# A change to a kernel

A Trainium2 kernel in raw Bass. Each change is traced through the code before it is run; then its result is given, and at the end why.

## The inputs

From the reference program:

~~~python
kernel_name = 'mk_dlrm_tower_d1_rec_r8_1a6e3d'
~~~

The reference program's inputs, by name, type and shape:

~~~text
r_dense_x: float32 [2048, 128]
ids: int32 [2048, 26]
tbl_0: float32 [1250, 128]
tbl_1: float32 [1250, 128]
tbl_2: float32 [1000, 128]
tbl_3: float32 [1000, 128]
tbl_4: float32 [1000, 128]
tbl_5: float32 [1000, 128]
tbl_6: float32 [1250, 128]
tbl_7: float32 [125000, 128]
tbl_8: float32 [12500, 128]
tbl_9: float32 [1000, 128]
tbl_10: float32 [1250, 128]
tbl_11: float32 [12500, 128]
tbl_12: float32 [1000, 128]
tbl_13: float32 [1250, 128]
tbl_14: float32 [12500, 128]
tbl_15: float32 [1250, 128]
tbl_16: float32 [12500, 128]
tbl_17: float32 [1000, 128]
tbl_18: float32 [12500, 128]
tbl_19: float32 [12500, 128]
tbl_20: float32 [12500, 128]
tbl_21: float32 [1000, 128]
tbl_22: float32 [1250, 128]
tbl_23: float32 [1250, 128]
tbl_24: float32 [1000, 128]
tbl_25: float32 [1000, 128]
W_top1: float32 [479, 512]
b_top1: float32 [512]
W_top2: float32 [512, 256]
b_top2: float32 [256]
W_top3: float32 [256, 1]
~~~

## The kernel

This version passes the check below. Parts that the changes do not touch are left out, as marked.

~~~python
import concourse.bass as bass
from concourse import mybir
from contextlib import ExitStack
import math
def diagonals(features):
    wide = features - 1
    half = wide // 2
    short = (half - 1) // 3
    split = 2 * short + 1
    first = [1, short + 1, split + 1]
    rest = [(half + 1, 0, half), (split, 0, half), (split, half, half)]
    return [[(n * wide, first[c] + n, 0, wide) for n in range(short)] + [(short * wide, *rest[c])] for c in range(3)]
def pairs(features):
    out = []
    for chunk in diagonals(features):
        for _, d, first, rows in chunk:
            for i in range(first, first + rows):
                a, b = i, i + d
                if b >= features:
                    a, b = i + 1, b - features
                out.append((min(a, b), max(a, b)))
    return out
def dlrm_tower_kernel(nc, x_t, ids_g, ids_h, gathered, held, often, w1, b1, w2, b2, w3, out):
# ... lines 24 to 27 left out
    ALU = mybir.AluOpType
    ACT = mybir.ActivationFunctionType
    UC = x_t.shape[1]
    UNITS, NH = ids_h.shape[0], ids_h.shape[1] // UC - 1
    D = gathered[0].shape[1]
    B = UNITS * UC
    NG = len(gathered)
    F = NG + 1 + NH
    DENSE = F - 1
    EXTRA = NH
    TILE = 128
    UNIT = UC // TILE
    S = 4
    SIDES = 2
    PAIR = S // SIDES
    FP = -(-F // 4) * 4
    M = PAIR * FP
    SIDE = 128 // SIDES
    FR = F + 1
    ROWS_UP = SIDE * (SIDES - 1) + M
    BANK = 512
    GB = 8
    BATCHES = UC // S // GB
    HALF = BATCHES // UNIT
    GROUPS = UC // S
    PAIRS = F * (F - 1) // 2
    ZC = 3
    ZR = PAIRS // ZC
    CHUNKS = diagonals(F)
    H1, H2 = w1.shape[1], w2.shape[1]
    N1, N2 = H1 // 128, H2 // 128
    HR = held.shape[0]
    HC = held.shape[1] // (NH * D)
    EC = often.shape[1] // D
    PC = 4
    PIECES = HC // PC
    SLOTS = NH + 1
    PER_ROW = 2
    AHEAD = 2
    DIRECT = 2
    BANKS = [(f, min(4, NG - f)) for f in range(0, NG, 4)]
    NB = len(BANKS)
    RING = 3
    GRING = 2
    HOTS = 4
    OFTEN = EXTRA_UNITS
    assert UNIT == 2 and N1 == 4 and N2 == 2 and NH % PER_ROW == 0
    assert ZC * ZR == PAIRS and HR == 128 and PC * PIECES == HC and GB * M <= BANK and FR <= FP
    assert min(OFTEN, default=2) >= 1
    def is_last(j):
        return j == UNITS - 1
    def merged(*spans):
        at = [(start + (end - start) * (n + 0.5) / len(steps), m, n, step)
              for m, (steps, start, end) in enumerate(spans) for n, step in enumerate(steps)]
        return [step for *_, step in sorted(at)]
    HELD_BACK = [("l1", n) for n in range(N1)] + [("l2", n) for n in range(N2)]
    def tables_of(i):
        return list(range(NH)) + ([EXTRA] if i in OFTEN else [])
    def pieces_of(o):
        chunks = EC if o == EXTRA else HC
        return [(c, min(PC, chunks - c)) for c in range(0, chunks, PC)]
    def bank_count(i, w):
        first, count = BANKS[w]
        return count - 1 if i in OFTEN and first + count == NG else count
    def hot_steps(o):
        return [("hot", (o, q)) for q in range(len(pieces_of(o)))]
    def steps(i):
        later, last = i > 0, is_last(i)
        rows = [("rows", w) for w in range(UNIT * NB)]
# ... lines 97 to 101 left out
        l2 = [("l2", n) for n in range(N2)] + [("weigh", 0)] if whole else []
# ... lines 103 to 105 left out
        after = {o: [] for o in tables}
# ... lines 107 to 131 left out
    def closes_bank(o):
        return o % 2 == 1 or o == EXTRA
# ... lines 134 to 137 left out
        for kind, k in plan[i]:
# ... lines 139 to 151 left out
    def pieces_by(i):
        return sum(len(pieces_of(o)) for u in range(i) for o in tables_of(u))
    def last_piece(i, o):
        return hot_nth[i, o, len(pieces_of(o)) - 1]
    ctx = ExitStack()
    with ctx:
        placed_at = {}
        def sb(name, shape, dt):
            placed_at[name] = -(-nc.sbuf_base // 32) * 32
            return ctx.enter_context(nc.sbuf_tensor(name, shape, dt))
        def sem(name):
            return ctx.enter_context(nc.semaphore(name))
        gram = sb("gram", [ROWS_UP, PAIR, F, GROUPS], fp32)
        z_h = sb("z_h", [ZR, ZC, UC], f32r)
        z_l = sb("z_l", [ZR, ZC, UC], f32r)
        h1_h = sb("h1_h", [128, N1, UC], f32r)
        h1_x = sb("h1_x", [128, 2, UC], fp32)
        h2 = nc.alloc_sbuf_tensor_at("h2", [128, N2, UC], fp32, offset=placed_at["z_h"])
        y = nc.alloc_sbuf_tensor_at("y", [1, UC], fp32, offset=placed_at["h1_x"])
        def raw_and_low(name, shape, raw_shape=None, raw_name=None):
            low = sb(name, shape, f32r)
            return nc.alloc_sbuf_tensor_at(raw_name or name[:-1] + "raw", raw_shape or shape, fp32,
                                           offset=placed_at[name]), low
        idx = sb("idx", [128, B // TILE, NG], i32)
        emb = sb("emb", [128, UNIT, NG, D], fp32)
        z_raw, h1_l = raw_and_low("h1_l", [128, N1, UC], [ZR, ZC, UC], "z_raw")
        dense = sb("dense", [128, UC], fp32)
        ident = sb("ident", [128, 128], fp32)
        row_ids = sb("row_ids", [HR, HC + EC], i32)
        ids_row = sb("ids_row", [128, SLOTS, UC], i32)
        hot = sb("hot", [HR, HOTS, PC, UC], f32r)
        late = {}
        late_at = placed_at["hot"]
        for name, shape, dt in (("z_raw", [ZR, ZC, UC], fp32), ("z_h", [ZR, ZC, UC], f32r), ("z_l", [ZR, ZC, UC], f32r),
                                ("den_h", [128, S, GROUPS], f32r), ("den_l", [128, S, GROUPS], f32r),
                                ("weigh", [128, 2, UC], fp32), ("y", [1, UC], fp32)):
            late[name] = nc.alloc_sbuf_tensor_at("late_" + name, shape, dt, offset=late_at)
            late_at += 4 * math.prod(shape[1:])
        assert late_at <= placed_at["hot"] + 4 * HOTS * PC * UC
        held_h = sb("held_h", [HR, NH, HC, D], f32r)
        held_raw, held_l = raw_and_low("held_l", [HR, NH, HC, D])
        if OFTEN:
            often_h = sb("often_h", [HR, EC, D], f32r)
            often_raw, often_l = raw_and_low("often_l", [HR, EC, D])
        feat = sb("feat", [128, UC, FP], fp32)
        den_h = sb("den_h", [128, S, GROUPS], f32r)
        den_l = sb("den_l", [128, S, GROUPS], f32r)
        w1z_h = sb("w1z_h", [ZR, ZC, H1], f32r)
        w1z_raw, w1z_l = raw_and_low("w1z_l", [ZR, ZC, H1])
        w1d_h = sb("w1d_h", [128, H1], f32r)
        w1d_raw, w1d_l = raw_and_low("w1d_l", [128, H1])
        w2_h = sb("w2_h", [128, N1, H2], f32r)
        w2_raw, w2_l = raw_and_low("w2_l", [128, N1, H2])
        w3_sb = sb("w3_sb", [128, N2], fp32)
        ones = sb("ones", [128, 1], fp32)
        b1_sb = sb("b1_sb", [128, N1], fp32)
        b2_sb = sb("b2_sb", [128, N2], fp32)
        weight_parts = [tuple(w[:, c, :] for w in (w1z_raw, w1z_h, w1z_l)) for c in range(ZC)]
        weight_parts += [tuple(w[:] for w in (w1d_raw, w1d_h, w1d_l))]
        weight_parts += [tuple(w[:, c:c + 2, :] for w in (w2_raw, w2_h, w2_l)) for c in range(0, N1, 2)]
        NW = len(weight_parts)
        products_dram = nc.dram_tensor("products_dram", [2, S, FR, F, GROUPS], fp32)
        def ps(name, shape):
            return ctx.enter_context(nc.psum_tensor(name, shape, fp32))
# ... lines 216 to 227 left out
        weights_in = sem("weights_in")
        small_in = sem("small_in")
# ... lines 230 to 248 left out
        dense_high = sem("dense_high")
        dense_low = sem("dense_low")
        z_in = [sem(f"z_in{c}") for c in range(ZC)]
        z_high = sem("z_high")
        z_low = sem("z_low")
        l1_done = sem("l1_done")
        h1_full = sem("h1_full")
        h1_high = sem("h1_high")
        h1_low = sem("h1_low")
        l2_done = sem("l2_done")
        h2_made = sem("h2_made")
        first_weighed = sem("first_weighed")
        weighed = sem("weighed")
        l3_done = sem("l3_done")
        y_made = sem("y_made")
        y_out = sem("y_out")
        block = ctx.enter_context(nc.Block())
        def reached(eng, s, value):
            if value > 0:
                eng.wait_ge(s, value)
        def copied_out(eng, i, *bank):
            eng.wait_ge(act_out, copy_nth[i, *bank] + 1)
        last_bank = {("l1", 0): (ps_feat, 0), ("l1", 1): (ps_feat, 1), ("l1", 2): (ps_feat, 2), ("l1", 3): (ps_gram, 0),
                     ("l2", 0): (ps_gram, 1), ("l2", 1): (ps_mix, 1), ("l3", 0): (ps_rows, 0)}
        mix = {("l1", 0): 0, ("l1", 1): 1, ("l1", 2): 0, ("l1", 3): 1, ("l2", 0): 0, ("l2", 1): 1, ("l3", 0): 0}
        def bank_of(j, kind, k):
            bank, slot = last_bank[kind, k] if is_last(j) else (ps_mix, mix[kind, k])
            return bank[:, slot, 0:UC]
        def products_out(eng, nth):
            reached(eng, gram_act, nth + 1)
        def products_copy(i, b):
            src = ps_gram[0:ROWS_UP, (i * BATCHES + b) % GRING, 0:GB * M].rearrange("p (g s f) -> p s f g", g=GB, f=FP)[:, :, 0:F, :]
            return gram[:, :, :, b * GB:(b + 1) * GB], src
        def slot_of(i, bank):
            return ring_nth[i, *bank] % RING
        def feature_bank(i, kind, k):
            if kind == "rows":
                h, first, n = k // NB, BANKS[k % NB][0], bank_count(i, k % NB)
                src = ps_feat[:, slot_of(i, (kind, k)), 0:n * TILE].rearrange("d (f b) -> d b f", f=n)
                return src, slice(first, first + n), slice(h * TILE, (h + 1) * TILE)
            if kind == "held" and 2 * k == EXTRA:
                return ps_feat[:, slot_of(i, (kind, k)), 0:UC].unsqueeze(2), slice(NG - 1, NG), slice(0, UC)
            if kind == "held":
                src = ps_feat[:, slot_of(i, (kind, k)), 0:2 * UC].rearrange("d (f b) -> d b f", f=2)
                return src, slice(NG + 2 * k, NG + 2 * k + 2), slice(0, UC)
            return dense[:].unsqueeze(2), slice(DENSE, DENSE + 1), slice(0, UC)
        def z_of(j):
            return (late["z_raw"], late["z_h"], late["z_l"]) if is_last(j) else (z_raw, z_h, z_l)
        def dense_of(j):
            return (late["den_h"], late["den_l"]) if is_last(j) else (den_h, den_l)
        def weigh_of(j):
            return late["weigh"] if j == UNITS - 2 else h1_x
        def y_of(j):
            return late["y"] if j == UNITS - 2 else y
        def dense_cols():
            return dense[:].rearrange("d (g s) -> d s g", s=S)
        def load_table(eng, o):
            eng.dma_start(held_raw[:, o, :, :], held[:, o * HC * D:(o + 1) * HC * D].rearrange("p (c d) -> p c d", c=HC)
                          ).then_inc(held_in[o], 16)
        def store_products(eng, i, which):
            for s in which:
                side, within = divmod(s, PAIR)
                row = side * SIDE + within * FP
                eng.dma_start(products_dram[i % 2, s, :, :, :], gram[row:row + FR, within, :, :]).then_inc(gram_stored, 16)
        def load_pairs(eng, i, which):
            for c, chunk in enumerate(CHUNKS):
                for p, d, row, rows in chunk[which]:
                    at = (i % 2) * S * FR * F * GROUPS + (row * (F + 1) + d) * GROUPS
                    eng.dma_start(z_of(i)[0][p:p + rows, c, :],
                                  bass.AP(products_dram, at, [[(F + 1) * GROUPS, rows], [FR * F * GROUPS, S], [1, GROUPS]])
                                  ).then_inc(z_in[c], 16)
        @block.sync
        def _(sp):
            def weights():
                for c in range(ZC):
                    sp.dma_start(w1z_raw[:, c, :], w1[c * ZR:(c + 1) * ZR, :]).then_inc(weights_in, 16)
                sp.dma_start(w1d_raw[:], w1[PAIRS:PAIRS + D, :]).then_inc(weights_in, 16)
                sp.dma_start(w2_raw[:], w2.rearrange("(c p) n -> p c n", p=128)).then_inc(weights_in, 16)
                sp.dma_start(w3_sb[:], w3[:, :]).then_inc(small_in, 16)
                sp.dma_start(b1_sb[:], b1[:, :]).then_inc(small_in, 16)
                sp.dma_start(b2_sb[:], b2[:, :]).then_inc(small_in, 16)
            def load_dense(i):
                reached(sp, dense_low, i)
                sp.dma_start(dense[:], x_t[i * D:(i + 1) * D, :]).then_inc(dense_in, 16)
            def load_ids_rows(i, p):
                first, end = p * PER_ROW, min((p + 1) * PER_ROW, SLOTS)
                users = [u for u in range(i) if end - 1 in tables_of(u)]
                if users:
                    sp.wait_ge(hot_made, last_piece(users[-1], end - 1) + 1)
                sp.dma_start(ids_row[:, first:end, :].rearrange("q o b -> q (o b)"),
                             ids_h[i:i + 1, first * UC:end * UC].to_broadcast([128, (end - first) * UC])
                             ).then_inc(ids_row_in[p], 16)
            def products_through_dram(i):
                sp.wait_ge(gram_act, (i + 1) * BATCHES)
                store_products(sp, i, range(S // 2) if is_last(i) else range(S))
                sp.wait_ge(gram_stored, (i + 1) * S * 16)
                if is_last(i):
                    sp.wait_ge(hot_used, len(hot_nth))
                else:
                    reached(sp, l2_done, i * N2)
                load_pairs(sp, i, slice(0, 3) if is_last(i) else slice(None))
            def store_y(j):
                sp.wait_ge(y_made, j + 1)
                sp.dma_start(out[:, j * UC:(j + 1) * UC], y_of(j)[:]).then_inc(y_out, 16)
            sp.dma_start(idx[:, 0:UNIT, :], ids_g[:, 0:UNIT, :]).then_inc(first_ids_in, 16)
            load_ids_rows(0, 0)
            sp.wait_ge(held_in[0], 16)
            for o in range(AHEAD, NH):
                if o % PER_ROW == 0:
                    load_ids_rows(0, o // PER_ROW)
                load_table(sp, o)
                if o == AHEAD:
                    sp.dma_start(idx[:, UNIT:, :], ids_g[:, UNIT:, :]).then_inc(other_ids_in, 16)
            load_dense(0)
            for i in range(UNITS):
                if i == 0:
                    weights()
                    if OFTEN:
                        sp.dma_start(often_raw[:], often.rearrange("p (c d) -> p c d", c=EC)).then_inc(often_in, 16)
                if not is_last(i):
                    for p in range(NH // PER_ROW):
                        load_ids_rows(i + 1, p)
                    if i + 1 in OFTEN:
                        load_ids_rows(i + 1, NH // PER_ROW)
                    load_dense(i + 1)
                if i > 0 and not is_last(i):
                    store_y(i - 1)
                products_through_dram(i)
            store_y(UNITS - 2)
            store_y(UNITS - 1)
            sp.wait_ge(y_out, 16 * UNITS)
        @block.gpsimd
        def _(pool):
            nc.gpsimd.iota(row_ids[:, 0:HC], pattern=[[1, HC]], base=0, channel_multiplier=HC).then_inc(numbered, 1)
            nc.gpsimd.iota(row_ids[:, HC:], pattern=[[1, EC]], base=0, channel_multiplier=EC).then_inc(numbered, 1)
            pool.wait_ge(cleared, 1)
            nc.gpsimd.affine_select(out=ident[:], in_=ident[:], compare_op=ALU.not_equal, fill=1.0, base=0,
                                    pattern=[[-1, 128]], channel_multiplier=1).then_inc(numbered, 1)
            def gather(i):
                for h in range(UNIT):
                    for w, (first, _) in enumerate(BANKS):
                        count = bank_count(i, w)
                        reached(pool, rows_full, (i - 1) * UNIT * NB + h * NB + w + 1)
                        for f in range(first, first + count):
                            table = gathered[f]
                            pool.indirect_dma_start(
                                emb[:, h, f, :], None, table,
                                bass.IndirectOffsetOnAxis(
                                    ap=idx[:, i * UNIT + h, f:f + 1].bitcast(u32), axis=0),
                            ).then_inc(rows_in[h][w], 16)
            pool.wait_ge(first_ids_in, 16)
            gather(0)
            pool.wait_ge(other_ids_in, 16)
            for i in range(1, UNITS):
                gather(i)
        @block.tensor
        def _(pe):
            def bank_free(i, bank):
                nth = ring_nth[i, *bank] - RING
                if nth >= 0:
                    copied_out(pe, *ring_bank[nth])
            def rows(i, k):
                h, w = k // NB, k % NB
                first, count = BANKS[w][0], bank_count(i, w)
                bank_free(i, ("rows", k))
                pe.wait_ge(rows_in[h][w], 16 * sum(bank_count(u, w) for u in range(i + 1)))
                for f in range(count):
                    ins = nc.tensor.transpose(ps_feat[:, slot_of(i, ("rows", k)), f * TILE:(f + 1) * TILE],
                                              emb[:, h, first + f, :], ident[:])
                ins.then_inc(rows_full, 1)
            def table(i, o):
                if o % 2 == 0:
                    bank_free(i, ("held", o // 2))
                if o == EXTRA:
                    if i == min(OFTEN):
                        pe.wait_ge(often_split, 1)
                    high, low = often_h, often_l
                else:
                    if i == 0:
                        pe.wait_ge(held_split, o + 1)
                    high, low = held_h[:, o, :, :], held_l[:, o, :, :]
                dst = ps_feat[:, slot_of(i, ("held", o // 2)), (o % 2) * UC:(o % 2 + 1) * UC]
                pieces = pieces_of(o)
                for q, (first, count) in enumerate(pieces):
                    n = hot_nth[i, o, q]
                    pe.wait_ge(hot_made, n + 1)
                    for c in range(count):
                        moving = hot[:, n % HOTS, c, :]
# ... lines 437 to 440 left out
            def products(i, b):
                if b % HALF == 0:
                    if i == 0:
                        pe.wait_ge(held_split, NH)
                    h = b // HALF
                    pe.wait_ge(act_out, max(n for (u, kind, k), n in copy_nth.items()
                                            if u == i and (kind != "rows" or k // NB <= h)) + 1)
                nth = i * BATCHES + b
                products_out(pe, nth - GRING)
                for g in range(GB):
                    for side in range(SIDES):
                        b0 = (b * GB + g) * S + side * PAIR
                        two = feat[:, b0:b0 + PAIR, :].rearrange("d s f -> d (s f)")
                        ins = nc.tensor.matmul(ps_gram[side * SIDE:side * SIDE + M, nth % GRING, g * M:(g + 1) * M],
                                               two, two, start=True, stop=True)
                ins.then_inc(gram_done, 1)
            def three(w_high, w_low, v_high, v_low):
                return [(w_high, v_high), (w_high, v_low), (w_low, v_high)]
            def l2_terms(k, c):
                n = slice(k * 128, (k + 1) * 128)
                return three(w2_h[:, c, n], w2_l[:, c, n], h1_h[:, c, :], h1_l[:, c, :])
            def l1_chunk(j, k, c):
                n = slice(k * 128, (k + 1) * 128)
                if c == 0:
                    terms = three(w1d_h[:, n], w1d_l[:, n], *(part[:, :, :] for part in dense_of(j)))
                else:
                    terms = three(w1z_h[:, c - 1, n], w1z_l[:, c - 1, n], *(part[:, c - 1, :] for part in z_of(j)[1:]))
                for m, term in enumerate(terms):
                    ins = nc.tensor.matmul(bank_of(j, "l1", k), *term, start=c == 0 and m == 0,
                                           stop=c == ZC and m == 2)
                if c == ZC:
                    ins.then_inc(l1_done, 1)
            def mix_free(j, kind, k):
                if kind == "l1" and k == 0:
                    reached(pe, y_made, j)
                elif kind == "l1" and k == 1:
                    reached(pe, h2_made, j * N2)
                elif kind == "l1":
                    pe.wait_ge(h1_high, j * N1 + k - 1)
                elif kind == "l2":
                    pe.wait_ge(h1_high, j * N1 + 3 + k)
                else:
                    pe.wait_ge(h2_made, j * N2 + 1)
            def later(j, kind, k):
                if not is_last(j):
                    mix_free(j, kind, k)
                if kind == "l1":
                    if k == 0:
                        pe.wait_ge(dense_low, j + 1)
                        pe.wait_ge(w_split, NW)
                    for c in range(ZC + 1):
                        if k == 0 and c > 0:
                            pe.wait_ge(z_low, j * ZC + c)
                        l1_chunk(j, k, c)
                elif kind == "l2":
                    for c in range(N1 - 1):
                        if k == 0:
                            pe.wait_ge(h1_low, j * N1 + c + 1)
                        for m, term in enumerate(l2_terms(k, c)):
                            nc.tensor.matmul(bank_of(j, "l2", k), *term, start=c == 0 and m == 0, stop=False)
                    if k == N2 - 1:
                        pe.wait_ge(h1_low, (j + 1) * N1)
                        for other in range(N2):
                            for m, term in enumerate(l2_terms(other, N1 - 1)):
                                ins = nc.tensor.matmul(bank_of(j, "l2", other), *term, start=False, stop=m == 2)
                            ins.then_inc(l2_done, 1)
                elif kind == "l3" and is_last(j):
                    o = bank_of(j, kind, k)
                    for c in range(N2):
                        pe.wait_ge(h2_made, j * N2 + c + 1)
                        ins = nc.tensor.matmul(o[0:1, :], w3_sb[:, c:c + 1], h2[:, c, :], start=c == 0, stop=c == N2 - 1)
                    ins.then_inc(l3_done, 1)
                elif kind == "l3":
                    pe.wait_ge(weighed, j + 1)
                    nc.tensor.matmul(bank_of(j, kind, k)[0:1, :], ones[:], weigh_of(j)[:, 1, :], start=True, stop=True
                                     ).then_inc(l3_done, 1)
            def unit(i):
                for kind, k in plan[i]:
                    if kind == "rows":
                        rows(i, k)
                    elif kind == "held":
                        table(i, k)
                    elif kind == "gram":
                        products(i, k)
                    elif kind in ("l1", "l2", "l3"):
                        later(i - 1, kind, k)
            pe.wait_ge(numbered, 3)
            pe.wait_ge(cleared, 4)
            unit(0)
            pe.wait_ge(small_in, 48)
            for i in range(1, UNITS):
                unit(i)
            j = UNITS - 1
            for kind, k in HELD_BACK:
                later(j - 1, kind, k)
            products_out(pe, (j + 1) * BATCHES - 1)
            products_out(pe, (j + 1) * BATCHES - 2)
            pe.wait_ge(dense_low, j + 1)
            for n in range(N1):
                l1_chunk(j, n, 0)
            for c in range(ZC):
                pe.wait_ge(z_low, j * ZC + c + 1)
                for n in range(N1):
                    l1_chunk(j, n, c + 1)
            later(j - 1, "l3", 0)
            pe.wait_ge(h2_made, j * N2)
            for n in range(N2):
                later(j, "l2", n)
            later(j, "l3", 0)
        @block.scalar
        def _(act):
            def table_raw(o):
                if o - 2 >= DIRECT:
                    act.wait_ge(held_split, o - 1)
                act.wait_ge(held_in[o], 16)
                nc.scalar.copy(ps_raw[o % 2], held_raw[:, o, :, :].rearrange("p c d -> p (c d)")).then_inc(raw_copied, 1)
            def table_high(o):
                act.wait_ge(held_in[o], 16)
                nc.scalar.copy(held_h[:, o, :, :], held_raw[:, o, :, :]).then_inc(held_high, 1)
            def weights_high(n):
                if n == 0:
                    act.wait_ge(weights_in, 16 * (ZC + 2))
                raw, high, _ = weight_parts[n]
                nc.scalar.copy(high, raw).then_inc(w_high, 1)
            def features(i, kind, k):
                if kind == "dense":
                    act.wait_ge(dense_in, 16 * (i + 1))
                    reached(act, gram_done, i * BATCHES)
                elif kind == "rows":
                    act.wait_ge(rows_full, i * UNIT * NB + k + 1)
                else:
                    act.wait_ge(hot_used, last_piece(i, min(2 * k + 1, EXTRA)) + 1)
                src, f, b = feature_bank(i, kind, k)
                nc.scalar.copy(feat[:, b, f], src).then_inc(act_out, 1)
            def dense_part(i):
                if is_last(i):
                    act.wait_ge(hot_used, len(hot_nth))
                else:
                    reached(act, l1_done, i * N1)
                nc.scalar.copy(dense_of(i)[0][:], dense_cols()).then_inc(dense_high, 1)
            def products(i, b):
                if b < 2:
                    reached(act, gram_stored, i * S * 16)
                act.wait_ge(gram_done, i * BATCHES + b + 1)
                nc.scalar.copy(*products_copy(i, b)).then_inc(gram_act, 1)
            def later(j, kind, k):
                if kind == "z":
                    act.wait_ge(z_in[k], 16 * len(CHUNKS[k]) * (j + 1))
                    if not is_last(j):
                        reached(act, l1_done, j * N1)
                        reached(act, weighed, j)
                    raw, high, _ = z_of(j)
                    nc.scalar.copy(high[:, k, :], raw[:, k, :]).then_inc(z_high, 1)
                elif kind == "l1":
                    act.wait_ge(h1_full, j * N1 + k + 1)
                    nc.scalar.activation(h1_h[:, k, :], bank_of(j, kind, k), ACT.Relu, bias=b1_sb[:, k:k + 1]
                                         ).then_inc(h1_high, 1)
                elif kind == "l2" and k == N2 - 1:
                    for n in range(N2):
                        act.wait_ge(l2_done, j * N2 + n + 1)
                        nc.scalar.activation(h2[:, n, :], bank_of(j, "l2", n), ACT.Relu,
                                             bias=b2_sb[:, n:n + 1]).then_inc(h2_made, 1)
            def unit(i):
                for kind, k in plan[i]:
                    if kind in ("rows", "dense"):
                        features(i, kind, k)
                    elif kind == "held" and closes_bank(k):
                        features(i, kind, k // 2)
                    elif kind == "gram":
                        products(i, k)
                    elif kind == "weights":
                        for n in range(NW):
                            weights_high(n)
                        if OFTEN:
                            act.wait_ge(often_in, 16)
                            nc.scalar.copy(often_h[:], often_raw[:]).then_inc(often_high, 1)
                    elif kind == "parts":
                        dense_part(i)
                    elif kind in ("z", "l1", "l2"):
                        later(i - 1, kind, k)
                    elif kind == "hot" and k[1] == 0 and i == 0 and k[0] + 1 < NH:
                        table_high(k[0] + 1)
                        table_raw(k[0] + 1)
            for o in range(AHEAD):
                load_table(act, o)
            act.wait_ge(cleared, 3)
            nc.scalar.copy(h1_x[:, 1, 0:1], ones[:])
            for o in range(3):
                table_high(o)
                if o >= DIRECT:
                    table_raw(o)
            unit(0)
            act.wait_ge(small_in, 48)
            for i in range(1, UNITS):
                unit(i)
            act.wait_ge(gram_act, UNITS * BATCHES)
            store_products(act, UNITS - 1, range(S // 2, S))
            for kind, k in HELD_BACK:
                if kind == "l1":
                    later(UNITS - 2, kind, k)
            act.wait_ge(gram_stored, UNITS * S * 16)
            load_pairs(act, UNITS - 1, slice(3, None))
            later(UNITS - 2, "l2", N2 - 1)
# ... lines 644 to 649 left out
        def _(dve):
            nc.vector.memset(ident[:], 0.0).then_inc(cleared, 1)
            nc.vector.memset(ones[:], 1.0).then_inc(cleared, 1)
            nc.vector.memset(ps_gram[:], 0.0).then_inc(cleared, 1)
            nc.vector.memset(feat[:, :, F:FP], 0.0).then_inc(cleared, 1)
            def table_low(o):
                dve.wait_ge(held_high, o + 1)
                if o < DIRECT:
                    nc.vector.tensor_tensor(held_l[:, o, :, :], held_raw[:, o, :, :], held_h[:, o, :, :].bitcast(fp32),
                                            ALU.subtract).then_inc(held_split, 1)
                else:
                    dve.wait_ge(raw_copied, o - DIRECT + 1)
                    nc.vector.tensor_tensor(held_l[:, o, :, :].rearrange("p c d -> p (c d)"), ps_raw[o % 2],
                                            held_h[:, o, :, :].rearrange("p c d -> p (c d)").bitcast(fp32),
                                            ALU.subtract).then_inc(held_split, 1)
            def weights_low(n):
                dve.wait_ge(w_high, n + 1)
                raw, high, low = weight_parts[n]
                nc.vector.tensor_tensor(low, raw, high.bitcast(fp32), ALU.subtract).then_inc(w_split, 1)
            def one_hot(i, o, q):
                n = hot_nth[i, o, q]
                first, count = pieces_of(o)[q]
                if q == 0:
                    p = o // PER_ROW
                    loads = sum(end in tables_of(u) for u in range(i + 1) for end in [min(p * PER_ROW + 1, EXTRA)])
                    dve.wait_ge(ids_row_in[p], 16 * loads)
                reached(dve, hot_used, n - HOTS + 1)
                number = (HC if o == EXTRA else 0) + first
                nc.vector.tensor_tensor(hot[:, n % HOTS, 0:count, :],
                                        bass.AP(ids_row, o * UC, [[SLOTS * UC, HR], [0, count], [1, UC]]),
                                        row_nums[:, number:number + count].unsqueeze(2).to_broadcast([HR, count, UC]),
                                        ALU.is_equal).then_inc(hot_made, 1)
            def dense_part(i):
                dve.wait_ge(dense_high, i + 1)
                high, low = dense_of(i)
                nc.vector.tensor_tensor(low[:], dense_cols(), high[:].bitcast(fp32), ALU.subtract
                                        ).then_inc(dense_low, 1)
            def weigh(j):
                dve.wait_ge(h2_made, (j + 1) * N2)
                to = weigh_of(j)
                nc.vector.tensor_scalar(to[:, 0, :], h2[:, 0, :], w3_sb[:, 0:1], None, ALU.mult
                                        ).then_inc(first_weighed, 1)
                dve.wait_ge(first_weighed, j + 1)
                nc.vector.scalar_tensor_tensor(to[:, 1, :], h2[:, 1, :], w3_sb[:, 1:2], to[:, 0, :],
                                               ALU.mult, ALU.add).then_inc(weighed, 1)
            def h1_lower(j, k):
                dve.wait_ge(h1_high, j * N1 + k + 1)
                dve.wait_ge(h1_full, j * N1 + k + 1)
                nc.vector.tensor_tensor(h1_l[:, k, :], h1_x[:, k % 2, :], h1_h[:, k, :].bitcast(fp32),
                                        ALU.subtract).then_inc(h1_low, 1)
            def later(j, kind, k):
                if kind == "z":
                    dve.wait_ge(z_high, j * ZC + k + 1)
                    raw, high, low = z_of(j)
                    nc.vector.tensor_tensor(low[:, k, :], raw[:, k, :], high[:, k, :].bitcast(fp32),
                                            ALU.subtract).then_inc(z_low, 1)
                elif kind == "l1":
                    dve.wait_ge(l1_done, j * N1 + k + 1)
                    if k == 0:
                        reached(dve, y_out, 16 * min(j, UNITS - 2))
                    if k >= 2:
                        dve.wait_ge(h1_low, j * N1 + k - 1)
                    nc.vector.tensor_scalar(h1_x[:, k % 2, :], bank_of(j, kind, k), b1_sb[:, k:k + 1], 0.0, ALU.add, ALU.max
                                            ).then_inc(h1_full, 1)
                    if k >= 1:
                        h1_lower(j, k - 1)
                    if k == N1 - 1:
                        h1_lower(j, k)
                elif kind == "weigh":
                    dve.wait_ge(h1_low, (j + 1) * N1)
                    weigh(j)
                elif kind == "l3":
                    dve.wait_ge(l3_done, j + 1)
                    nc.vector.tensor_copy(y_of(j)[:].rearrange("o (g s) -> o s g", s=S),
                                          bank_of(j, kind, k)[0:1, :].rearrange("o (s g) -> o s g", s=S)).then_inc(y_made, 1)
            def unit(i):
                for kind, k in plan[i]:
                    if kind == "hot":
                        if i == 0 and k[1] == 0:
                            table_low(k[0])
                        one_hot(i, *k)
                    elif kind == "next hot":
                        if not is_last(i):
                            one_hot(i + 1, *k)
                    elif kind == "weights low":
                        if OFTEN:
                            dve.wait_ge(often_high, 1)
                            nc.vector.tensor_tensor(often_l[:], often_raw[:], often_h[:].bitcast(fp32), ALU.subtract
                                                    ).then_inc(often_split, 1)
                        for n in range(NW):
                            weights_low(n)
                    elif kind == "parts":
                        dense_part(i)
                    elif kind in ("z", "l1", "weigh", "l3"):
                        later(i - 1, kind, k)
            dve.wait_ge(numbered, 2)
            nc.vector.tensor_copy(row_nums, row_ids[:]).then_inc(rows_numbered, 1)
            dve.wait_ge(rows_numbered, 1)
            for o in range(2):
                for q in range(PIECES):
                    one_hot(0, o, q)
                table_low(o)
            unit(0)
            dve.wait_ge(small_in, 48)
            for i in range(1, UNITS):
                unit(i)
            for kind, k in HELD_BACK:
                if kind == "l1":
                    later(UNITS - 2, kind, k)
            for c in range(ZC):
                later(UNITS - 1, "z", c)
            later(UNITS - 2, "weigh", 0)
            for n in range(N1):
                later(UNITS - 1, "l1", n)
            later(UNITS - 2, "l3", 0)
            later(UNITS - 1, "l3", 0)
SAMPLES = 256
HELD = 10
EXTRA_UNITS = (1, 3, 5, 7)
def kernel(**inputs):
    import numpy as _np
# ... lines 771 to 773 left out
    lay = {name: _np.asarray(a) for name, a in inputs.items()}
# ... lines 775 to 789 left out
    short = -fewest % 128
    lay["often"] = _np.pad(lay[f"tbl_{often}"], ((0, -lay[f"tbl_{often}"].shape[0] % 128), (0, 0))).reshape(128, -1)
    lay["held"] = _np.concatenate([_np.pad(lay.pop(f"tbl_{t}"), ((0, short), (0, 0))).reshape(128, -1) for t in held], 1)
    lay["ids"] = lay["ids"][:, gathered].reshape(-1, 128, len(gathered)).transpose(1, 0, 2)
    dim = lay["r_dense_x"].shape[1]
    lay["dense_t"] = lay.pop("r_dense_x").reshape(-1, SAMPLES, dim).transpose(0, 2, 1).reshape(-1, SAMPLES)
    for name in ("b_top1", "b_top2", "W_top3"):
        lay[name] = lay[name].reshape(-1, 128).T
    nc = _bacc.Bacc("TRN2", target_bir_lowering=False, num_devices=1, dynamic_dma_scratch_size=4096)
    arrays, ap = {}, {}
    for name, a in lay.items():
        a = _np.ascontiguousarray(a)
        arrays[f"in_{name}"] = a
        ap[name] = nc.dram_tensor(f"in_{name}", a.shape, _mybir.dt.from_np(a.dtype), kind="ExternalInput").ap()
    rows = lay["ids_h"].shape[0] * SAMPLES
    out = nc.dram_tensor("out_y", (1, rows), _mybir.dt.float32, kind="ExternalOutput").ap()
# ... lines 806 to 811 left out
~~~

## The check

Each version is built for the chip and then run in the instruction-level simulator with its race detector on. The run must end, and the outputs must be finite and agree with the reference within bounds. A version can fail by a data race, a semaphore race, a deadlock, NaN or inf, wrong values, a read of memory that it has not written, or a refusal by the build. The simulator fills memory that was never written with NaN and refuses most reads of bytes that still belong to an earlier tile.

## Change 1, to the kernel above

~~~diff
--- before.py
+++ after.py
@@ -162,8 +162,8 @@
         def sem(name):
             return ctx.enter_context(nc.semaphore(name))
         gram = sb("gram", [ROWS_UP, PAIR, F, GROUPS], fp32)
-        z_h = sb("z_h", [ZR, ZC, UC], f32r)
-        z_l = sb("z_l", [ZR, ZC, UC], f32r)
+        z_h = sb("z_h", [ZR + 1, ZC, UC], f32r)
+        z_l = sb("z_l", [ZR + 1, ZC, UC], f32r)
         h1_h = sb("h1_h", [128, N1, UC], f32r)
         h1_x = sb("h1_x", [128, 2, UC], fp32)
         h2 = nc.alloc_sbuf_tensor_at("h2", [128, N2, UC], fp32, offset=placed_at["z_h"])
@@ -182,7 +182,7 @@
         hot = sb("hot", [HR, HOTS, PC, UC], f32r)
         late = {}
         late_at = placed_at["hot"]
-        for name, shape, dt in (("z_raw", [ZR, ZC, UC], fp32), ("z_h", [ZR, ZC, UC], f32r), ("z_l", [ZR, ZC, UC], f32r),
+        for name, shape, dt in (("z_raw", [ZR, ZC, UC], fp32), ("z_h", [ZR + 1, ZC, UC], f32r), ("z_l", [ZR + 1, ZC, UC], f32r),
                                 ("den_h", [128, S, GROUPS], f32r), ("den_l", [128, S, GROUPS], f32r),
                                 ("weigh", [128, 2, UC], fp32), ("y", [1, UC], fp32)):
             late[name] = nc.alloc_sbuf_tensor_at("late_" + name, shape, dt, offset=late_at)
@@ -196,17 +196,17 @@
         feat = sb("feat", [128, UC, FP], fp32)
         den_h = sb("den_h", [128, S, GROUPS], f32r)
         den_l = sb("den_l", [128, S, GROUPS], f32r)
-        w1z_h = sb("w1z_h", [ZR, ZC, H1], f32r)
-        w1z_raw, w1z_l = raw_and_low("w1z_l", [ZR, ZC, H1])
+        w1z_h = sb("w1z_h", [ZR + 1, ZC, H1], f32r)
+        w1z_raw, w1z_l = raw_and_low("w1z_l", [ZR + 1, ZC, H1])
         w1d_h = sb("w1d_h", [128, H1], f32r)
         w1d_raw, w1d_l = raw_and_low("w1d_l", [128, H1])
         w2_h = sb("w2_h", [128, N1, H2], f32r)
         w2_raw, w2_l = raw_and_low("w2_l", [128, N1, H2])
         w3_sb = sb("w3_sb", [128, N2], fp32)
         ones = sb("ones", [128, 1], fp32)
-        b1_sb = sb("b1_sb", [128, N1], fp32)
         b2_sb = sb("b2_sb", [128, N2], fp32)
-        weight_parts = [tuple(w[:, c, :] for w in (w1z_raw, w1z_h, w1z_l)) for c in range(ZC)]
+        z_rows = [ZR + (c == ZC - 1) for c in range(ZC)]
+        weight_parts = [tuple(w[0:z_rows[c], c, :] for w in (w1z_raw, w1z_h, w1z_l)) for c in range(ZC)]
         weight_parts += [tuple(w[:] for w in (w1d_raw, w1d_h, w1d_l))]
         weight_parts += [tuple(w[:, c:c + 2, :] for w in (w2_raw, w2_h, w2_l)) for c in range(0, N1, 2)]
         NW = len(weight_parts)
@@ -252,11 +252,12 @@
         z_high = sem("z_high")
         z_low = sem("z_low")
         l1_done = sem("l1_done")
-        h1_full = sem("h1_full")
+        bias_row = sem("bias_row")
         h1_high = sem("h1_high")
         h1_low = sem("h1_low")
         l2_done = sem("l2_done")
         h2_made = sem("h2_made")
+        h2_last = sem("h2_last")
         first_weighed = sem("first_weighed")
         weighed = sem("weighed")
         l3_done = sem("l3_done")
@@ -321,11 +322,11 @@
         def _(sp):
             def weights():
                 for c in range(ZC):
-                    sp.dma_start(w1z_raw[:, c, :], w1[c * ZR:(c + 1) * ZR, :]).then_inc(weights_in, 16)
+                    sp.dma_start(w1z_raw[0:ZR, c, :], w1[c * ZR:(c + 1) * ZR, :]).then_inc(weights_in, 16)
+                sp.dma_start(w1z_raw[ZR:ZR + 1, ZC - 1, :], b1[:, :]).then_inc(weights_in, 16)
                 sp.dma_start(w1d_raw[:], w1[PAIRS:PAIRS + D, :]).then_inc(weights_in, 16)
                 sp.dma_start(w2_raw[:], w2.rearrange("(c p) n -> p c n", p=128)).then_inc(weights_in, 16)
                 sp.dma_start(w3_sb[:], w3[:, :]).then_inc(small_in, 16)
-                sp.dma_start(b1_sb[:], b1[:, :]).then_inc(small_in, 16)
                 sp.dma_start(b2_sb[:], b2[:, :]).then_inc(small_in, 16)
             def load_dense(i):
                 reached(sp, dense_low, i)
@@ -464,7 +465,9 @@
                 if c == 0:
                     terms = three(w1d_h[:, n], w1d_l[:, n], *(part[:, :, :] for part in dense_of(j)))
                 else:
-                    terms = three(w1z_h[:, c - 1, n], w1z_l[:, c - 1, n], *(part[:, c - 1, :] for part in z_of(j)[1:]))
+                    rows = slice(0, z_rows[c - 1])
+                    terms = three(w1z_h[rows, c - 1, n], w1z_l[rows, c - 1, n],
+                                  *(part[rows, c - 1, :] for part in z_of(j)[1:]))
                 for m, term in enumerate(terms):
                     ins = nc.tensor.matmul(bank_of(j, "l1", k), *term, start=c == 0 and m == 0,
                                            stop=c == ZC and m == 2)
@@ -476,9 +479,9 @@
                 elif kind == "l1" and k == 1:
                     reached(pe, h2_made, j * N2)
                 elif kind == "l1":
-                    pe.wait_ge(h1_high, j * N1 + k - 1)
+                    pe.wait_ge(h1_low, j * N1 + k - 1)
                 elif kind == "l2":
-                    pe.wait_ge(h1_high, j * N1 + 3 + k)
+                    pe.wait_ge(h1_low, j * N1 + 3 + k)
                 else:
                     pe.wait_ge(h2_made, j * N2 + 1)
             def later(j, kind, k):
@@ -488,6 +491,7 @@
                     if k == 0:
                         pe.wait_ge(dense_low, j + 1)
                         pe.wait_ge(w_split, NW)
+                        pe.wait_ge(bias_row, 2)
                     for c in range(ZC + 1):
                         if k == 0 and c > 0:
                             pe.wait_ge(z_low, j * ZC + c)
@@ -507,7 +511,10 @@
                 elif kind == "l3" and is_last(j):
                     o = bank_of(j, kind, k)
                     for c in range(N2):
-                        pe.wait_ge(h2_made, j * N2 + c + 1)
+                        if c == 0:
+                            pe.wait_ge(h2_made, j * N2 + 1)
+                        else:
+                            pe.wait_ge(h2_last, 1)
                         ins = nc.tensor.matmul(o[0:1, :], w3_sb[:, c:c + 1], h2[:, c, :], start=c == 0, stop=c == N2 - 1)
                     ins.then_inc(l3_done, 1)
                 elif kind == "l3":
@@ -527,7 +534,7 @@
             pe.wait_ge(numbered, 3)
             pe.wait_ge(cleared, 4)
             unit(0)
-            pe.wait_ge(small_in, 48)
+            pe.wait_ge(small_in, 32)
             for i in range(1, UNITS):
                 unit(i)
             j = UNITS - 1
@@ -559,7 +566,7 @@
                 nc.scalar.copy(held_h[:, o, :, :], held_raw[:, o, :, :]).then_inc(held_high, 1)
             def weights_high(n):
                 if n == 0:
-                    act.wait_ge(weights_in, 16 * (ZC + 2))
+                    act.wait_ge(weights_in, 16 * (ZC + 3))
                 raw, high, _ = weight_parts[n]
                 nc.scalar.copy(high, raw).then_inc(w_high, 1)
             def features(i, kind, k):
@@ -572,12 +579,17 @@
                     act.wait_ge(hot_used, last_piece(i, min(2 * k + 1, EXTRA)) + 1)
                 src, f, b = feature_bank(i, kind, k)
                 nc.scalar.copy(feat[:, b, f], src).then_inc(act_out, 1)
+            def bias_ones(j):
+                nc.scalar.copy(z_of(j)[1][96:ZR + 1, ZC - 1, :], ones[96:ZR + 1, :].to_broadcast([ZR + 1 - 96, UC])
+                               ).then_inc(bias_row, 1)
             def dense_part(i):
                 if is_last(i):
                     act.wait_ge(hot_used, len(hot_nth))
                 else:
                     reached(act, l1_done, i * N1)
                 nc.scalar.copy(dense_of(i)[0][:], dense_cols()).then_inc(dense_high, 1)
+                if is_last(i):
+                    bias_ones(i)
             def products(i, b):
                 if b < 2:
                     reached(act, gram_stored, i * S * 16)
@@ -590,13 +602,12 @@
                         reached(act, l1_done, j * N1)
                         reached(act, weighed, j)
                     raw, high, _ = z_of(j)
-                    nc.scalar.copy(high[:, k, :], raw[:, k, :]).then_inc(z_high, 1)
+                    nc.scalar.copy(high[0:ZR, k, :], raw[:, k, :]).then_inc(z_high, 1)
                 elif kind == "l1":
-                    act.wait_ge(h1_full, j * N1 + k + 1)
-                    nc.scalar.activation(h1_h[:, k, :], bank_of(j, kind, k), ACT.Relu, bias=b1_sb[:, k:k + 1]
-                                         ).then_inc(h1_high, 1)
+                    act.wait_ge(l1_done, j * N1 + k + 1)
+                    nc.scalar.activation(h1_h[:, k, :], bank_of(j, kind, k), ACT.Relu).then_inc(h1_high, 1)
                 elif kind == "l2" and k == N2 - 1:
-                    for n in range(N2):
+                    for n in range(1 if is_last(j) else N2):
                         act.wait_ge(l2_done, j * N2 + n + 1)
                         nc.scalar.activation(h2[:, n, :], bank_of(j, "l2", n), ACT.Relu,
                                              bias=b2_sb[:, n:n + 1]).then_inc(h2_made, 1)
@@ -625,12 +636,13 @@
                 load_table(act, o)
             act.wait_ge(cleared, 3)
             nc.scalar.copy(h1_x[:, 1, 0:1], ones[:])
+            bias_ones(0)
             for o in range(3):
                 table_high(o)
                 if o >= DIRECT:
                     table_raw(o)
             unit(0)
-            act.wait_ge(small_in, 48)
+            act.wait_ge(small_in, 32)
             for i in range(1, UNITS):
                 unit(i)
             act.wait_ge(gram_act, UNITS * BATCHES)
@@ -681,45 +693,46 @@
                                         ALU.is_equal).then_inc(hot_made, 1)
             def dense_part(i):
                 dve.wait_ge(dense_high, i + 1)
+                if i == 0 or is_last(i):
+                    bias_zeros(i)
                 high, low = dense_of(i)
                 nc.vector.tensor_tensor(low[:], dense_cols(), high[:].bitcast(fp32), ALU.subtract
                                         ).then_inc(dense_low, 1)
+            def bias_zeros(j):
+                dve.wait_ge(bias_row, 3 if is_last(j) else 1)
+                nc.vector.tensor_tensor(z_of(j)[2][96:ZR + 1, ZC - 1, :], ones[96:ZR + 1, :].to_broadcast([ZR + 1 - 96, UC]),
+                                        z_of(j)[1][96:ZR + 1, ZC - 1, :].bitcast(fp32), ALU.subtract).then_inc(bias_row, 1)
             def weigh(j):
                 dve.wait_ge(h2_made, (j + 1) * N2)
                 to = weigh_of(j)
+                if j < UNITS - 2:
+                    reached(dve, y_out, 16 * j)
                 nc.vector.tensor_scalar(to[:, 0, :], h2[:, 0, :], w3_sb[:, 0:1], None, ALU.mult
                                         ).then_inc(first_weighed, 1)
                 dve.wait_ge(first_weighed, j + 1)
                 nc.vector.scalar_tensor_tensor(to[:, 1, :], h2[:, 1, :], w3_sb[:, 1:2], to[:, 0, :],
                                                ALU.mult, ALU.add).then_inc(weighed, 1)
-            def h1_lower(j, k):
-                dve.wait_ge(h1_high, j * N1 + k + 1)
-                dve.wait_ge(h1_full, j * N1 + k + 1)
-                nc.vector.tensor_tensor(h1_l[:, k, :], h1_x[:, k % 2, :], h1_h[:, k, :].bitcast(fp32),
-                                        ALU.subtract).then_inc(h1_low, 1)
             def later(j, kind, k):
                 if kind == "z":
                     dve.wait_ge(z_high, j * ZC + k + 1)
                     raw, high, low = z_of(j)
-                    nc.vector.tensor_tensor(low[:, k, :], raw[:, k, :], high[:, k, :].bitcast(fp32),
+                    nc.vector.tensor_tensor(low[0:ZR, k, :], raw[:, k, :], high[0:ZR, k, :].bitcast(fp32),
                                             ALU.subtract).then_inc(z_low, 1)
                 elif kind == "l1":
-                    dve.wait_ge(l1_done, j * N1 + k + 1)
-                    if k == 0:
-                        reached(dve, y_out, 16 * min(j, UNITS - 2))
-                    if k >= 2:
-                        dve.wait_ge(h1_low, j * N1 + k - 1)
-                    nc.vector.tensor_scalar(h1_x[:, k % 2, :], bank_of(j, kind, k), b1_sb[:, k:k + 1], 0.0, ALU.add, ALU.max
-                                            ).then_inc(h1_full, 1)
-                    if k >= 1:
-                        h1_lower(j, k - 1)
-                    if k == N1 - 1:
-                        h1_lower(j, k)
+                    dve.wait_ge(h1_high, j * N1 + k + 1)
+                    nc.vector.scalar_tensor_tensor(h1_l[:, k, :], bank_of(j, kind, k), 0.0, h1_h[:, k, :].bitcast(fp32),
+                                                   ALU.max, ALU.subtract).then_inc(h1_low, 1)
+                elif kind == "l2":
+                    dve.wait_ge(l2_done, j * N2 + k + 1)
+                    nc.vector.tensor_scalar(h2[:, k, :], bank_of(j, kind, k), b2_sb[:, k:k + 1], 0.0, ALU.add, ALU.max
+                                            ).then_inc(h2_last, 1)
                 elif kind == "weigh":
                     dve.wait_ge(h1_low, (j + 1) * N1)
                     weigh(j)
                 elif kind == "l3":
                     dve.wait_ge(l3_done, j + 1)
+                    if is_last(j):
+                        dve.wait_ge(y_out, 16 * (UNITS - 2))
                     nc.vector.tensor_copy(y_of(j)[:].rearrange("o (g s) -> o s g", s=S),
                                           bank_of(j, kind, k)[0:1, :].rearrange("o (s g) -> o s g", s=S)).then_inc(y_made, 1)
             def unit(i):
@@ -750,7 +763,7 @@
                     one_hot(0, o, q)
                 table_low(o)
             unit(0)
-            dve.wait_ge(small_in, 48)
+            dve.wait_ge(small_in, 32)
             for i in range(1, UNITS):
                 unit(i)
             for kind, k in HELD_BACK:
@@ -761,6 +774,7 @@
             later(UNITS - 2, "weigh", 0)
             for n in range(N1):
                 later(UNITS - 1, "l1", n)
+            later(UNITS - 1, "l2", N2 - 1)
             later(UNITS - 2, "l3", 0)
             later(UNITS - 1, "l3", 0)
 SAMPLES = 256
@@ -793,8 +807,9 @@
     lay["ids"] = lay["ids"][:, gathered].reshape(-1, 128, len(gathered)).transpose(1, 0, 2)
     dim = lay["r_dense_x"].shape[1]
     lay["dense_t"] = lay.pop("r_dense_x").reshape(-1, SAMPLES, dim).transpose(0, 2, 1).reshape(-1, SAMPLES)
-    for name in ("b_top1", "b_top2", "W_top3"):
+    for name in ("b_top2", "W_top3"):
         lay[name] = lay[name].reshape(-1, 128).T
+    lay["b_top1"] = lay["b_top1"].reshape(1, -1)
     nc = _bacc.Bacc("TRN2", target_bir_lowering=False, num_devices=1, dynamic_dma_scratch_size=4096)
     arrays, ap = {}, {}
     for name, a in lay.items():
~~~

### Trace

1. Hunks in order:
- z_h, z_l, w1z_* and late z_h/z_l gain one partition.
- b1_sb goes, and z_rows sets chunk heights.
- Semaphores: h1_full goes; bias_row and h2_last arrive.
- b1 is loaded into row ZR of w1z_raw chunk 2; weights_in expects ZC+3 and small_in expects 32.
- l1_chunk slices rows.
- mix_free waits on h1_low.
- Last l3 waits on h2_last.
- ACT gains bias_ones, drops the l1 bias, and makes one h2 half in the last unit.
- DVE gains bias_zeros, an l1 straight from PSUM, and an l2. The y_out wait moves from l1 to weigh and the last l3.
- The host lays b_top1 out as one row.

2. Shapes. The bias slices start at 96, so ZR must lie in 96..127. With F = 27, PAIRS = 351 and ZR = 117, so the slices cover partitions 96..117, 22 rows starting on a quadrant. This F is an inference from the sizes. `z_rows` is [117, 117, 118]. All added rows are partitions, so bytes per partition do not grow. Stationary and moving operands of chunk 2 both have 118 rows.

3. Load counts. weights_in gets 3 + 1 + 1 + 1 = 6 loads, and `16 * (ZC + 3)` is 96. small_in gets w3 and b2, 32. Both waits take the full total. b1 is [1, 512] and its destination `w1z_raw[ZR:ZR + 1, ZC - 1, :]` is [1, 512]. The split reads `w[0:z_rows[c], c, :]`, so row 117 is split for chunk 2 only, and only chunk 2 reads it.

4. Bias arithmetic. Row 117 of z_h is 1.0 and of z_l is 1.0 - 1.0 = 0. The three terms give b_high + 0 + b_low. Values are right.

5. Does h2, placed over z_h, erase the ones? h2 uses 2*256*4 = 2048 bytes per partition; chunk 2 of z_h begins at byte 2048. Row 117 survives every unit, because the z copies write `[0:ZR]` only.

6. Who writes `ones` before bias_ones(0)? DVE's second memset; ACT has `act.wait_ge(cleared, 3)` just before. bias_zeros waits bias_row >= 1, so it follows too. Its two SBUF inputs both start at 96, the same quadrant.

7. Can ACT's first z copy overwrite rows 96..116 of z_h while bias_zeros(0) reads them? The copy waits z_in[2]; SP issues load_pairs(0) after load_dense(1), which waits dense_low >= 1. DVE emits that increment after bias_zeros(0), and its queue is strict FIFO. Ordered.

8. The same question for the last unit. ACT's z copy needs z_in[2] complete, including pairs that ACT itself loads after its held-back l1. Held-back l1 k = 2 needs l1_done, and PE reached it through `pe.wait_ge(h1_low, j * N1 + k - 1)`. That h1_low comes from DVE after unit(last), hence after its "parts" step. The plan lines are partly left out, but "parts" is run inside unit. Ordered.

9. bias_row values: ACT makes 1, DVE 2, ACT 3, DVE 4. Could ones(last) stand in for zeros(0) in PE's wait for 2? ones(last) follows hot_used of every piece, and PE passed its wait for 2 back in unit 1. No. PE never waits for 4, but it waits dense_low UNITS, which follows bias_zeros(last), itself behind the wait for 3. The late rows are written first.

10. l1 from PSUM. ACT waits l1_done and writes h1_h; DVE waits h1_high, then reads the same bank, so ACT and DVE never share it at one time. The stt has a single PSUM input. PE reuses the bank after DVE: k=2 waits h1_low +1, k=3 +2, l2 0 +3, l2 1 +4. Each is the exact previous user of that mix slot. `z_raw` under h1_l has been read by ACT (z_high) and DVE by then.

11. Last l2. ACT reads ps_gram slot 1 and DVE reads ps_mix slot 1: different banks. h2_made ends at j*N2+1 and PE takes the second half by h2_last >= 1. DVE order is l1(last), l2, l3(U-2), l3(U-1); PE issues l3(U-2) before l2(last). No cycle appears. b2_sb and small_in are waited for.

12. y_out, let U = UNITS. y lies over h1_x slot 0. Before, DVE waited `16 * min(j, UNITS - 2)` at l1 k = 0: for j = U-2 that was 16*(U-2), taken before y of U-2 was made. Now weigh(j) waits 16*j only for j < U-2. For j = 1 this is 16, and store 1 cannot be issued before weigh(1) leads to y_made 2. Exact. For j = U-3 it is 16*(U-3), likewise exact.

13. The last wait is `dve.wait_ge(y_out, 16 * (UNITS - 2))` in l3 of U-1. Just before it on DVE, l3 of U-2 has incremented y_made to U-1, which releases `store_y(UNITS - 2)` on SP. So, as far as y_made goes, the stores of U-3 and of U-2 may both be in flight on y_out. With U = 8 as an example, the wait is 96, meant as stores 0..5, while store 6 may already be adding its 16.

14. Does anything order store U-3's completion before store U-2's issue? SP issues store U-3 in loop i = U-2 and never waits y_out until the end. weigh(U-2) skips the wait, the l1 wait is deleted, and the printed ACT and PE code never waits on y_out. ACT lines 644 to 649 are left out and no edit is shown there. gram_stored concerns other DMAs. The Trainium skill states that DMA completion is not FIFO per issuing engine, and that two DMAs in flight on one semaphore can pass a count meant for the first; for HWDGE, unused engines' increments are posted at once. So 16*(U-2) can be met by increments of store U-2 too.

15. Is it closed by distance in time? Store U-3 is issued over a unit earlier, so values would come out right, but a race detector that goes by ordering does not credit elapsed time.

16. Weighing. Bias rows, PSUM turns and the h2 split all close on quoted waits. The one opening is the y_out wait moved behind the release of the next store on the same semaphore. It is expected to be reported as a semaphore race, since a wait can be met by different increments. The doubt is whether the detector treats two stores on one queue as ordered.

Verdict before the run: it fails with a semaphore race (chance of passing: 32 in 100).

### Result

The version failed with a semaphore race.

~~~text
SemaphoreRace: DVE (I-6279) waits for semaphore $166 y_out >= 96, which can be met by SP (I-326) (incremented it to 96) and also by SP (I-364) (incremented it to 112): on hardware the wait may pass after either.
~~~

## Trying a fix

Steps 13 and 14 found it: DVE's wait for y_out >= 96 is `16 * (UNITS - 2)` with UNITS 8, I-326 is store 5 and I-364 store 6. The wait must precede the y_made increment of unit UNITS - 2, which releases store 6.

~~~diff
--- before.py
+++ after.py
@@ -732,5 +732,5 @@
                 elif kind == "l3":
                     dve.wait_ge(l3_done, j + 1)
-                    if is_last(j):
+                    if j == UNITS - 2:
                         dve.wait_ge(y_out, 16 * (UNITS - 2))
                     nc.vector.tensor_copy(y_of(j)[:].rearrange("o (g s) -> o s g", s=S),
~~~

Store 6 needs y_made 7, which DVE now makes only after its wait, so 96 can come from stores 0 to 5 alone. DVE's queue order keeps the last write of `y` behind the same wait. No deadlock is expected: store 5 needs y_made 6, made earlier, and SP issues it before the last unit's work. The waits in `weigh` already precede their releases. The remaining risk is a second race hidden in the bias rows or PSUM turns. Chance of passing: 87 in 100.

The patched version passed the check.

The run confirms that the moved wait removes the race and that no deadlock or second fault shows; the patched version was not run on a chip. The patch cures the fault. It gives up only the freedom of the unit 6 copy, which writes `late["y"]`, to run before store 5 completes. "The wait must precede" is too strong: an SP wait for 96 before `store_y(UNITS - 2)`, or a separate semaphore, would also serve.

## Why change 1 failed

The deciding rule is in the Trainium skill's page "DMA: Bandwidth & Descriptors": two DMAs in flight on one semaphore can fill each other's count. A count stands for the earlier stores only if the next store's increments are ordered after the wait, or after the increments that the wait counts.

Before the change, the `reached(dve, y_out, 16 * min(j, UNITS - 2))` of l1 k = 0 held that order, ahead of every later `y_made`.

Store 5 is issued in loop i = 6, ahead of gram stores that SP waits for, so actual damage on a chip is unlikely; not run.

The trace in hindsight. The verdict was right, and steps 12 to 14 decided it: the old l1 wait for 96 preceded the making of y of unit 6, while the moved one followed it. Step 2 rested on an inferred F = 27, and step 8 partly on unprinted plan lines. Step 14 noted the left-out ACT lines; the message confirms that they do not order the stores. Step 15's "values would come out right" is a guess that was not run. The result settles step 16's doubt for this wait: the `y_out` increments of these two stores on the SP queue are not treated as ordered. The pass of the patched version agrees with steps 3 to 11, which found no other opening.

To carry over. When a wait on a shared DMA completion semaphore is moved, check whether the same engine has by then released the next DMA that increments it. Unless something else holds that DMA back until the wait has passed or the counted increments have arrived, the wait has to come before the release for its count to stand for the earlier DMAs.
